# Re-phasing the SP and GpSimd programs by half a batch, and moving the hi/lo split of the aggregation operand later on ScalarE and VectorE

A Trainium2 kernel in raw Bass, reviewed for correctness before it was run.

## The reference

~~~python
import numpy as np
import jax
import jax.numpy as jnp
def _softmax(x, axis=-1):
    return jax.nn.softmax(x, axis=axis)
def _gelu(x):
    return jax.nn.gelu(x, approximate=True)
def _silu(x):
    return jax.nn.silu(x)
def _sigmoid(x):
    return jax.nn.sigmoid(x)
def _layernorm(x, axis=-1, eps=1e-05):
    m = jnp.mean(x, axis=axis, keepdims=True)
    v = jnp.var(x, axis=axis, keepdims=True)
    return (x - m) / jnp.sqrt(v + eps)
def _scatter_add(tgt, idx, src, axis=0):
    return tgt.at[idx].add(src)
def _segment_sum(src, seg, n):
    return jax.ops.segment_sum(src, seg, n)
kernel_name = 'mk_adj_resnorm_d2_adj_r2_a6e598'
def setup_inputs(seed: int=0):
    np.random.seed(seed)
    _w = jnp.asarray
    def _rec_inputs():
        import jax
        import jax.numpy as jnp
        _gk = jax.random.key(seed)
        x = -0.0003929 + 0.9999 * jax.random.normal(jax.random.fold_in(_gk, 1), (8, 1024, 128), jnp.float32)
        _w = (1.0 + jnp.arange(1024, dtype=jnp.float32)) ** (-0.5)
        _w = _w / _w.mean()
        _pij = jnp.clip(0.015625 * _w[:, None] * _w[None, :], 0.0, 1.0)
        _a = jax.random.uniform(jax.random.fold_in(_gk, 2), (8, 1024, 1024)) < _pij
        _af = _a.astype(jnp.float32)
        adj = _af
        return (x, adj)
    x, adj = _rec_inputs()
    def _L0_gnn_setup():
        import jax, jax.numpy as jnp
        import numpy as np
        NEG = 9000000000000000.0
        key = jax.random.key(seed)
        ks = jax.random.split(key, 7)
        B, N, DIN, H, DOUT = (128, 256, 128, 128, 128)
        x = jax.random.normal(ks[0], (B, N, DIN), dtype=jnp.float32)
        mask = (jax.random.uniform(ks[1], (B, N, N)) > 0.5).astype(jnp.float32)
        def lin(k, fan_in, fan_out):
            kw, kb = jax.random.split(k)
            bound = 1.0 / np.sqrt(fan_in)
            W = jax.random.uniform(kw, (fan_in, fan_out), minval=-bound, maxval=bound, dtype=jnp.float32)
            b = jax.random.uniform(kb, (fan_out,), minval=-bound, maxval=bound, dtype=jnp.float32)
            return (W, b)
        Wv, bv = lin(ks[2], DIN, H)
        Wk, bk = lin(ks[3], DIN, H)
        Wq, bq = lin(ks[4], DIN, H)
        Wo, bo = lin(ks[5], H, DOUT)
        return {'x': x, 'mask': mask, 'Wv': Wv, 'bv': bv, 'Wk': Wk, 'bk': bk, 'Wq': Wq, 'bq': bq, 'Wo': Wo, 'bo': bo}
    _L0_gnn_all = _L0_gnn_setup()
    _L0_gnn_in = {k: v for k, v in _L0_gnn_all.items() if k in ('Wv', 'bv', 'Wk', 'bk', 'Wq', 'bq', 'Wo', 'bo')}
    del _L0_gnn_all
    def _L1_gnn_setup():
        import jax, jax.numpy as jnp
        import numpy as np
        B, N, D = (2, 2048, 128)
        key = jax.random.key(seed)
        ks = jax.random.split(key, 6)
        return {'hidden': jax.random.normal(ks[0], (B, N, D), dtype=jnp.float32), 'mask': jax.random.uniform(ks[1], (B, N, N), dtype=jnp.float32), 'W_w': jax.random.normal(ks[2], (D, D), dtype=jnp.float32) * 0.05, 'W_b': jax.random.normal(ks[3], (D,), dtype=jnp.float32) * 0.05, 'a_w': jax.random.normal(ks[4], (2 * D,), dtype=jnp.float32) * 0.05, 'a_b': jax.random.normal(ks[5], (1,), dtype=jnp.float32) * 0.05}
    _L1_gnn_all = _L1_gnn_setup()
    _L1_gnn_in = {k: v for k, v in _L1_gnn_all.items() if k in ('W_w', 'W_b', 'a_w', 'a_b')}
    del _L1_gnn_all
    return {'x': x, 'adj': adj, 'L0_gnn_Wv': _L0_gnn_in['Wv'], 'L0_gnn_bv': _L0_gnn_in['bv'], 'L0_gnn_Wk': _L0_gnn_in['Wk'], 'L0_gnn_bk': _L0_gnn_in['bk'], 'L0_gnn_Wq': _L0_gnn_in['Wq'], 'L0_gnn_bq': _L0_gnn_in['bq'], 'L0_gnn_Wo': _L0_gnn_in['Wo'], 'L0_gnn_bo': _L0_gnn_in['bo'], 'L1_gnn_W_w': _L1_gnn_in['W_w'], 'L1_gnn_W_b': _L1_gnn_in['W_b'], 'L1_gnn_a_w': _L1_gnn_in['a_w'], 'L1_gnn_a_b': _L1_gnn_in['a_b']}
def reference(x, adj, L0_gnn_Wv, L0_gnn_bv, L0_gnn_Wk, L0_gnn_bk, L0_gnn_Wq, L0_gnn_bq, L0_gnn_Wo, L0_gnn_bo, L1_gnn_W_w, L1_gnn_W_b, L1_gnn_a_w, L1_gnn_a_b):
    import jax
    import jax.numpy as jnp
    def _L0_gnn_ref(x, mask, Wv, bv, Wk, bk, Wq, bq, Wo, bo):
        import jax, jax.numpy as jnp
        import numpy as np
        NEG = 9000000000000000.0
        v = jax.nn.relu(jnp.einsum('bnd,dh->bnh', x, Wv) + bv)
        q = jax.nn.relu(jnp.einsum('bnd,dh->bnh', x, Wq) + bq)
        k = jax.nn.relu(jnp.einsum('bnd,dh->bnh', x, Wk) + bk)
        scores = jnp.einsum('bnh,bmh->bnm', q, k)
        att = jax.nn.softmax(scores * mask - NEG * (1.0 - mask), axis=2)
        out = jnp.einsum('bnm,bmh->bnh', att, v)
        out = jax.nn.relu(jnp.einsum('bnh,ho->bno', out, Wo) + bo)
        return out
    def _L1_gnn_ref(hidden, mask, W_w, W_b, a_w, a_b):
        import jax, jax.numpy as jnp
        import numpy as np
        B, N, D = (2, 2048, 128)
        h = jnp.einsum('bnd,ed->bne', hidden, W_w) + W_b
        Dh = h.shape[-1]
        a1, a2 = (a_w[:Dh], a_w[Dh:])
        e = h @ a1
        f = h @ a2
        logits = e[:, :, None] + f[:, None, :] + a_b[0]
        u = mask * jnp.exp(logits)
        a = u / jnp.sum(u, axis=2, keepdims=True)
        h_prime = jnp.einsum('bnm,bmd->bnd', a, h)
        return h_prime
    x = _layernorm(x + _L0_gnn_ref(x, adj, L0_gnn_Wv, L0_gnn_bv, L0_gnn_Wk, L0_gnn_bk, L0_gnn_Wq, L0_gnn_bq, L0_gnn_Wo, L0_gnn_bo), axis=-1)
    x = _layernorm(x + _L1_gnn_ref(x, adj, L1_gnn_W_w, L1_gnn_W_b, L1_gnn_a_w, L1_gnn_a_b), axis=-1)
    return x
_drawn_inputs = setup_inputs
def setup_inputs(seed=0):
    import zlib
    import numpy as np
    out = dict(_drawn_inputs(seed))
    spreads = {}
    factors = {'L0_gnn_bv': 4.866, 'L0_gnn_bk': 8.0, 'L0_gnn_bq': 8.0}
    for name, (base, spread) in spreads.items():
        noise = np.random.default_rng([zlib.crc32(name.encode()), seed]).standard_normal(out[name].shape)
        drawn = base * np.exp(spread * noise) if base else spread * noise
        out[name] = jnp.asarray(drawn.astype(out[name].dtype))
    for name, factor in factors.items():
        out[name] = (out[name] * factor).astype(out[name].dtype)
    return out
~~~

## The kernel before

This version passed the check below.

~~~python
from contextlib import ExitStack
import concourse.bass as bass
from concourse import mybir
F32 = mybir.dt.float32
F32R = mybir.dt.float32r
BF16 = mybir.dt.bfloat16
ACT = mybir.ActivationFunctionType
ALU = mybir.AluOpType
AX_X = mybir.AxisListType.X
EPS = 1e-5
PENALTY = float(2 ** 53)
def resnorm_kernel(nc, x, adj, Wv, bv, Wk, bk, Wq, bq, Wo, bo, Ww, Wb, aw, ab, out):
    B, N, D = x.shape
    P = 128
    T = N // P
    HALF = N // 2
    TH = T // 2
    PAIR = 2 * P
    E1 = D + 2
    G1 = D + 1
    RING = 2
    LOADS = 12
    assert D == P and T == 8 and B % 2 == 0 and B >= 4
    with ExitStack() as ctx:
        def sb(name, shape, dt=F32):
            return ctx.enter_context(nc.sbuf_tensor(name, shape, dt))
        def psum(name):
            return ctx.enter_context(nc.psum_tensor(name, [P, 512], F32))
        def sem(name):
            return ctx.enter_context(nc.semaphore(name))
        adj_in = sb("adj_in", [P, RING, N])
        penalty = [sb(f"penalty{p}", [P, T, N], BF16) for p in range(2)]
        adj_t = sb("adj_t", [P, T, N], F32R)
        prob = [sb(f"prob{p}", [P, N]) for p in range(2)]
        prob_th = [sb(f"prob_th{p}", [P, T, PAIR], F32R) for p in range(2)]
        prob_tl = [sb(f"prob_tl{p}", [P, T, PAIR], F32R) for p in range(2)]
        qh, ql, kh, kl = (sb(n, [P, N], F32R) for n in ("qh", "ql", "kh", "kl"))
        qf = sb("qf", [P, N])
        kvf = sb("kvf", [P, N])
        xth, xtl = sb("xth", [P, N], F32R), sb("xtl", [P, N], F32R)
        vh, vl = sb("vh", [P, T, D], F32R), sb("vl", [P, T, D], F32R)
        avh, avl = sb("avh", [P, N], F32R), sb("avl", [P, N], F32R)
        x_in = [sb(f"x_in{p}", [P, T, D]) for p in range(2)]
        x1 = sb("x1", [P, T, D])
        h = sb("h", [P, T, E1])
        g = sb("g", [P, T, 2, G1], F32R)
        gs = sb("gs", [P, T, G1])
        out_sb = sb("out_sb", [P, T, D])
        ident = sb("ident", [P, P])
        ident16 = sb("ident16", [P, P], BF16)
        wqh, wql, wkh, wkl, wvh, wvl, woh, wol = (
            sb(n, [P, D], F32R) for n in ("wqh", "wql", "wkh", "wkl", "wvh", "wvl", "woh", "wol"))
        w1h, w1l = sb("w1h", [P, E1], F32R), sb("w1l", [P, E1], F32R)
        bv_row, bo_row, h_bias = sb("bv_row", [P, D]), sb("bo_row", [P, D]), sb("h_bias", [P, E1])
        cols = sb("cols", [P, 8])
        BQ, BK, A1, A2, WB, AB = range(6)
        neg_max = sb("neg_max", [P, T])
        row_sum = [sb(f"row_sum{p}", [P, T]) for p in range(2)]
        inv_sum = sb("inv_sum", [P, T])
        ef = sb("ef", [P, T, 2])
        den, inv_den, scale1 = (sb(n, [P, T]) for n in ("den", "inv_den", "scale1"))
        stat0, stat1 = sb("stat0", [P, T, 6]), sb("stat1", [P, T, 6])
        mv0, mv1 = sb("mv0", [P, T, 2]), sb("mv1", [P, T, 2])
        var0, var1, rstd0, rstd1 = (sb(n, [P, T]) for n in ("var0", "var1", "rstd0", "rstd1"))
        minus_half = sb("minus_half", [P, T])
        raw = [x1[:, j, :] for j in range(5)]
        w1f = gs[:, 0:2, :].rearrange("p a b -> p (a b)")[:, 0:E1]
        wb_wide = out_sb[:, 0, :]
        rhs1 = gs[:, 2:4, :].rearrange("p a b -> p (a b)")[:, 0:E1]
        s_ps = ctx.enter_context(nc.psum_tensor("s_ps", [P, 2, HALF], F32))
        pt_ps = [psum(f"pt_ps{k}") for k in range(2)]
        av_ps = psum("av_ps")
        m_ps = [psum(f"m_ps{k}") for k in range(2)]
        at_ps = psum("at_ps")
        at16 = at_ps[:, :].bitcast(BF16).rearrange("p (c n) -> p c n", n=P)
        w_in = sem("w_in")
        ident_ok, raw_ok, w_ok, set_full, set_ok = (sem(n) for n in ("ident_ok", "raw_ok", "w_ok", "set_full", "set_ok"))
        adj_arrived = [sem(f"adj_arrived{r}") for r in range(RING)]
        x_arrived = [sem(f"x_arrived{p}") for p in range(2)]
        out_free = sem("out_free")
        penalty_done = sem("penalty_done")
        adjt_full, adjt_done = sem("adjt_full"), sem("adjt_done")
        xt_full, xth_done, xtl_done = sem("xt_full"), sem("xth_done"), sem("xtl_done")
        q_full, q_evac, k_full, k_evac = (sem(n) for n in ("q_full", "q_evac", "k_full", "k_evac"))
        qh_done, ql_done, kh_done, kl_done = (sem(n) for n in ("qh_done", "ql_done", "kh_done", "kl_done"))
        v_full, v_evac, vh_done, vl_done = (sem(n) for n in ("v_full", "v_evac", "vh_done", "vl_done"))
        s_full, z_done, p_done = sem("s_full"), sem("z_done"), sem("p_done")
        pt_full, pth_done, ptl_done = sem("pt_full"), sem("pth_done"), sem("ptl_done")
        av_full, avh_done, avl_done = sem("av_full"), sem("avh_done"), sem("avl_done")
        inv_done = sem("inv_done")
        o_full, o_evac, y_done = (sem(n) for n in ("o_full", "o_evac", "y_done"))
        stat0_done, mv0_done, var0_done, rstd0_done, x1_done = (
            sem(n) for n in ("stat0_done", "mv0_done", "var0_done", "rstd0_done", "x1_done"))
        x1t_full, x1th_done, x1tl_done = sem("x1t_full"), sem("x1th_done"), sem("x1tl_done")
        h_full, h_evac = sem("h_full"), sem("h_evac")
        ef_done, g_done, gh_done, gl_done = (sem(n) for n in ("ef_done", "g_done", "gh_done", "gl_done"))
        agg_full, agg_done = sem("agg_full"), sem("agg_done")
        den_done, inv_den_done, scale1_done = (sem(n) for n in ("den_done", "inv_den_done", "scale1_done"))
        f_mul, f_add = sem("f_mul"), sem("f_add")
        stat1_done, mv1_done, var1_done, rstd1_done, centred, out_done = (
            sem(n) for n in ("stat1_done", "mv1_done", "var1_done", "rstd1_done", "centred", "out_done"))
        passed = sem("passed")
        x_dram = x.rearrange("b (t p) d -> b p t d", p=P)
        out_dram = out.rearrange("b (t p) d -> b p t d", p=P)
        adj_dram = adj.rearrange("b (t p) m -> b t p m", p=P)
        def batch(dram, b):
            return dram[bass.ds(b, 1)].squeeze(0)
        def is_first(b, i=0):
            return isinstance(b, int) and b == 0 and i == 0
        def half(ap, k):
            return ap[:, k * HALF:(k + 1) * HALF]
        def blk(ap, i):
            return ap[:, i * P:(i + 1) * P]
        def over(ap, n):
            return ap.unsqueeze(2).broadcast_to([P, ap.shape[1], n])
        def rows(ap, n):
            return ap.unsqueeze(1).broadcast_to([P, n, ap.shape[1]])
        def in_order(eng, head, rest, tail):
            head()
            rest(0, 0, False, True)
            with eng.Fori(0, (B - 2) // 2) as k:
                rest(2 * k + 1, 1, True, True)
                rest(2 * k + 2, 0, True, True)
            rest(B - 1, (B - 1) % 2, True, False)
            tail()
        def stand_alone(eng):
            eng.sem_inc(passed, 1)
        block = ctx.enter_context(nc.Block())
        @block.sync
        def _(sp):
            def load_x(b, p, prev):
                if prev:
                    sp.wait_ge(y_done, 2 * (b - 1))
                sp.dma_start(x_in[p][:, :, :], batch(x_dram, b)).then_inc(x_arrived[p], 16)
            def load_adj(b, i, first=False):
                if not first:
                    sp.wait_ge(penalty_done, T * b + i - RING + 1)
                sp.dma_start(adj_in[:, i % RING, :], batch(adj_dram, b)[i]).then_inc(adj_arrived[i % RING], 16)
            def store(b):
                sp.wait_ge(out_done, b + 1)
                sp.dma_start(batch(out_dram, b), out_sb[:, :, :]).then_inc(out_free, 16)
            def head():
                load_x(0, 0, False)
                weights = ((raw[0], Wq), (raw[1], Wk), (raw[2], Wv), (raw[3], Wo), (raw[4], Ww))
                for dst, src in weights:
                    sp.dma_start(dst, src).then_inc(w_in, 16)
                with nc.allow_non_contiguous_dma(reason="a few vectors, once"):
                    for c, vec in ((BQ, bq), (BK, bk), (WB, Wb)):
                        sp.dma_start(cols[:, c:c + 1], vec.unsqueeze(1)).then_inc(w_in, 16)
                    sp.dma_start(cols[:, A1:A2 + 1], aw.rearrange("(c p) -> p c", c=2)).then_inc(w_in, 16)
                sp.dma_start(cols[:, AB:AB + 1], ab.partition_broadcast(P)).then_inc(w_in, 16)
                sp.dma_start(bv_row[:, :], bv.partition_broadcast(P)).then_inc(w_in, 16)
                sp.dma_start(bo_row[:, :], bo.partition_broadcast(P)).then_inc(w_in, 16)
                for i in range(T):
                    load_adj(0, i, i < RING)
            def rest(b, p, prev, nxt):
                if nxt:
                    load_x(b + 1, 1 - p, prev)
                    for i in range(T):
                        load_adj(b + 1, i)
                if prev:
                    store(b - 1)
            def tail():
                store(B - 1)
                sp.wait_ge(out_free, 16 * (B + 1))
            in_order(sp, head, rest, tail)
        @block.gpsimd
        def _(pool):
            gp = nc.gpsimd
            def convert(b, i, p, used):
                if used:
                    pool.wait_ge(adjt_done, T * (b - 2) + i + 1)
                pool.wait_ge(adj_arrived[i % RING], 16 * ((T // RING) * b + i // RING + 1))
                stand_alone(pool)
                gp.tensor_scalar(penalty[p][:, i, :], adj_in[:, i % RING, :], -PENALTY, PENALTY,
                                 ALU.mult, ALU.add).then_inc(penalty_done, 1)
            def rstd(b, mv, var, rstd, mv_done, var_done, rstd_done):
                pool.wait_ge(mv_done, T * (b + 1))
                stand_alone(pool)
                gp.tensor_scalar(var[:, :], mv[:, :, 1], EPS, None, ALU.add).then_inc(var_done, 1)
                pool.wait_ge(var_done, b + 1)
                gp.tensor_tensor(rstd[:, :], var[:, :], minus_half[:, :], ALU.pow).then_inc(rstd_done, 1)
            def weigh(b):
                pool.wait_ge(ef_done, b + 1)
                gp.tensor_tensor(h[:, :, 0:D], h[:, :, 0:D], over(ef[:, :, 1], D), ALU.mult).then_inc(g_done, 1)
                gp.tensor_copy(h[:, :, D:G1], ef[:, :, 1:2]).then_inc(g_done, 1)
            def residual1(b):
                pool.wait_ge(scale1_done, b + 1)
                gp.tensor_tensor(gs[:, :, 0:D], gs[:, :, 0:D], over(scale1[:, :], D), ALU.mult).then_inc(f_mul, 1)
                pool.wait_ge(f_mul, b + 1)
                gp.tensor_tensor(gs[:, :, 0:D], gs[:, :, 0:D], x1[:, :, :], ALU.add).then_inc(f_add, 1)
            def norm1(b):
                rstd(b, mv1, var1, rstd1, mv1_done, var1_done, rstd1_done)
                pool.wait_ge(out_free, 16 * (b + 1))
                gp.tensor_tensor(out_sb[:, :, :], gs[:, :, 0:D], over(mv1[:, :, 0], D), ALU.subtract).then_inc(centred, 1)
                pool.wait_ge(centred, b + 1)
                pool.wait_ge(rstd1_done, b + 1)
                gp.tensor_tensor(out_sb[:, :, :], out_sb[:, :, :], over(rstd1[:, :], D), ALU.mult).then_inc(out_done, 1)
            def head():
                gp.memset(ident[:, :], 1.0).then_inc(ident_ok, 1)
                pool.wait_ge(ident_ok, 1)
                gp.affine_select(out=ident[:, :], in_=ident[:, :], compare_op=ALU.is_equal, fill=0.0, base=0,
                                 pattern=[[-1, P]], channel_multiplier=1).then_inc(ident_ok, 1)
                gp.memset(minus_half[:, :], -0.5).then_inc(out_free, 16)
                pool.wait_ge(ident_ok, 2)
                gp.tensor_copy(ident16[:, :], ident[:, :]).then_inc(ident_ok, 1)
                for i in range(T):
                    convert(0, i, 0, False)
            def rest(b, p, prev, nxt):
                if nxt:
                    for i in range(4):
                        convert(b + 1, i, 1 - p, prev)
                if prev:
                    weigh(b - 1)
                if nxt:
                    convert(b + 1, 4, 1 - p, prev)
                    convert(b + 1, 5, 1 - p, prev)
                if prev:
                    residual1(b - 1)
                if nxt:
                    convert(b + 1, 6, 1 - p, prev)
                    convert(b + 1, 7, 1 - p, prev)
                rstd(b, mv0, var0, rstd0, mv0_done, var0_done, rstd0_done)
                if prev:
                    norm1(b - 1)
            def tail():
                weigh(B - 1)
                residual1(B - 1)
                norm1(B - 1)
            in_order(pool, head, rest, tail)
        @block.scalar
        def _(act):
            sc = nc.scalar
            def probs(b, i, p):
                act.wait_ge(z_done, T * b + i + 1)
                sc.activation(prob[i % 2][:, :], prob[i % 2][:, :], ACT.Exp, bias=neg_max[:, i:i + 1], scale=-1.0,
                              accum_out=row_sum[p][:, i:i + 1]).then_inc(p_done, 1)
            def prob_hi(b, i):
                n = i // 2
                if not (isinstance(b, int) and 4 * b + n - 1 <= 0):
                    act.wait_ge(av_full, (T // 2) * b + n - 1)
                for k in range(2):
                    act.wait_ge(pt_full, 2 * (T * b + i) + k + 1)
                    sc.activation(prob_th[n % 2][:, k * TH:(k + 1) * TH, (i % 2) * P:(i % 2 + 1) * P],
                                  pt_ps[k][:, :].rearrange("p (c n) -> p c n", n=P), ACT.Copy).then_inc(pth_done, 1)
            def adj_back(b, i):
                act.wait_ge(adjt_full, T * b + i + 1)
                sc.activation(adj_t[:, :, i * P:(i + 1) * P], at16, ACT.Copy, bias=1.0,
                              scale=-1.0 / PENALTY).then_inc(adjt_done, 1)
            def av_hi(b, n):
                act.wait_ge(av_full, (T // 2) * b + n + 1)
                sc.activation(avh[:, n * PAIR:(n + 1) * PAIR], av_ps[:, 0:PAIR], ACT.Copy).then_inc(avh_done, 1)
            def both_hi(b, full, done):
                for k in range(2):
                    act.wait_ge(full, 2 * b + k + 1)
                    sc.activation(half(xth, k), m_ps[k][:, :], ACT.Copy).then_inc(done, 1)
            def q_out(b):
                for k in range(2):
                    act.wait_ge(q_full, 2 * b + k + 1)
                    sc.activation(half(qf, k), m_ps[k][:, :], ACT.Relu, bias=cols[:, BQ:BQ + 1]).then_inc(q_evac, 1)
                for k in range(2):
                    act.wait_ge(q_evac, 2 * b + k + 1)
                    sc.activation(half(qh, k), half(qf, k), ACT.Copy, scale=-1.0).then_inc(qh_done, 1)
            def k_out(b, prev):
                if prev:
                    act.wait_ge(vl_done, 2 * b)
                for k in range(2):
                    act.wait_ge(k_full, 2 * b + k + 1)
                    sc.activation(half(kvf, k), m_ps[k][:, :], ACT.Relu, bias=cols[:, BK:BK + 1]).then_inc(k_evac, 1)
                for k in range(2):
                    act.wait_ge(k_evac, 2 * b + k + 1)
                    sc.activation(half(kh, k), half(kvf, k), ACT.Copy).then_inc(kh_done, 1)
            def v_hi(b):
                for k in range(2):
                    act.wait_ge(v_evac, 2 * b + k + 1)
                    sc.activation(vh[:, k * TH:(k + 1) * TH, :], half(kvf, k).rearrange("p (t d) -> p t d", d=D),
                                  ACT.Relu).then_inc(vh_done, 1)
            def exp_ef(b):
                act.wait_ge(h_evac, (T // 2) * (b + 1))
                sc.activation(ef[:, :, :], h[:, :, D:E1], ACT.Exp).then_inc(ef_done, 1)
            def g_hi(b):
                act.wait_ge(g_done, 2 * (b + 1))
                sc.activation(g[:, :, 0, :], h[:, :, 0:G1], ACT.Copy).then_inc(gh_done, 1)
            def start(b, p, prev, cur):
                if cur:
                    probs(b, 0, p)
                if prev:
                    av_hi(b - 1, 3)
                    adj_back(b - 1, 0)
                if cur:
                    prob_hi(b, 0)
                    probs(b, 1, p)
                    v_hi(b)
                if prev:
                    adj_back(b - 1, 1)
                if cur:
                    prob_hi(b, 1)
                    probs(b, 2, p)
                if prev:
                    adj_back(b - 1, 2)
                if cur:
                    prob_hi(b, 2)
                    probs(b, 3, p)
                    av_hi(b, 0)
                if prev:
                    adj_back(b - 1, 3)
                if cur:
                    prob_hi(b, 3)
                    probs(b, 4, p)
                if prev:
                    adj_back(b - 1, 4)
            def rest(b, p, prev, nxt):
                prob_hi(b, 4)
                probs(b, 5, p)
                if prev:
                    both_hi(b - 1, x1t_full, x1th_done)
                av_hi(b, 1)
                if prev:
                    adj_back(b - 1, 5)
                prob_hi(b, 5)
                probs(b, 6, p)
                if prev:
                    exp_ef(b - 1)
                if nxt:
                    both_hi(b + 1, xt_full, xth_done)
                if prev:
                    adj_back(b - 1, 6)
                    g_hi(b - 1)
                probs(b, 7, p)
                if nxt:
                    q_out(b + 1)
                if prev:
                    adj_back(b - 1, 7)
                if nxt:
                    k_out(b + 1, True)
                av_hi(b, 2)
                prob_hi(b, 6)
                prob_hi(b, 7)
                start(b + 1, 1 - p, True, nxt)
            def head():
                both_hi(0, xt_full, xth_done)
                act.wait_ge(w_in, 16 * LOADS)
                q_out(0)
                k_out(0, False)
                start(0, 0, False, True)
            def tail():
                both_hi(B - 1, x1t_full, x1th_done)
                exp_ef(B - 1)
                g_hi(B - 1)
                for i in range(5, T):
                    adj_back(B - 1, i)
            in_order(act, head, rest, tail)
        @block.vector
        def _(dve):
            v = nc.vector
            def mask_max(b, i, p):
                dve.wait_ge(s_full, T * b + i + 1)
                dve.wait_ge(penalty_done, T * b + i + 1)
                if not (isinstance(b, int) and T * b + i < 2):
                    dve.wait_ge(pt_full, 2 * (T * b + i - 1))
                stand_alone(dve)
                v.tensor_tensor_reduce(out=prob[i % 2][:, :], in0=s_ps[:, :, :].rearrange("p a n -> p (a n)"),
                                       in1=penalty[p][:, i, :], scale=1.0, scalar=3e38, op0=ALU.add, op1=ALU.min,
                                       accum_out=neg_max[:, i:i + 1]).then_inc(z_done, 1)
            def prob_lo(b, i):
                n = i // 2
                for k in range(2):
                    at = (slice(None), slice(k * TH, (k + 1) * TH), slice((i % 2) * P, (i % 2 + 1) * P))
                    dve.wait_ge(pth_done, 2 * (T * b + i) + k + 1)
                    v.tensor_tensor(prob_tl[n % 2][at], pt_ps[k][:, :].rearrange("p (c n) -> p c n", n=P),
                                    prob_th[n % 2][at].bitcast(F32), ALU.subtract).then_inc(ptl_done, 1)
            def av_lo(b, n):
                dve.wait_ge(avh_done, (T // 2) * b + n + 1)
                at = slice(n * PAIR, (n + 1) * PAIR)
                v.tensor_tensor(avl[:, at], av_ps[:, 0:PAIR], avh[:, at].bitcast(F32), ALU.subtract).then_inc(avl_done, 1)
            def both_lo(b, hi_done, done):
                for k in range(2):
                    dve.wait_ge(hi_done, 2 * b + k + 1)
                    v.tensor_tensor(half(xtl, k), m_ps[k][:, :], half(xth, k).bitcast(F32), ALU.subtract).then_inc(done, 1)
            def qk_lo(b):
                for k in range(2):
                    dve.wait_ge(qh_done, 2 * b + k + 1)
                    v.scalar_tensor_tensor(out=half(ql, k), in0=half(qf, k), scalar=-1.0, in1=half(qh, k).bitcast(F32),
                                           op0=ALU.mult, op1=ALU.subtract).then_inc(ql_done, 1)
                for k in range(2):
                    dve.wait_ge(kh_done, 2 * b + k + 1)
                    v.tensor_tensor(half(kl, k), half(kvf, k), half(kh, k).bitcast(F32), ALU.subtract).then_inc(kl_done, 1)
            def v_out(b):
                dve.wait_ge(kl_done, 2 * (b + 1))
                for k in range(2):
                    dve.wait_ge(v_full, 2 * b + k + 1)
                    v.tensor_tensor(half(kvf, k).rearrange("p (t d) -> p t d", d=D),
                                    m_ps[k][:, :].rearrange("p (t d) -> p t d", d=D),
                                    rows(bv_row[:, :], TH), ALU.add).then_inc(v_evac, 1)
            def v_lo(b):
                for k in range(2):
                    dve.wait_ge(vh_done, 2 * b + k + 1)
                    v.scalar_tensor_tensor(out=vl[:, k * TH:(k + 1) * TH, :].rearrange("p t d -> p (t d)"), in0=half(kvf, k), scalar=0.0,
                                           in1=vh[:, k * TH:(k + 1) * TH, :].rearrange("p t d -> p (t d)").bitcast(F32), op0=ALU.max,
                                           op1=ALU.subtract).then_inc(vl_done, 1)
            def o_out(b, p):
                dve.wait_ge(p_done, T * (b + 1))
                v.reciprocal(inv_sum[:, :], row_sum[p][:, :]).then_inc(inv_done, 1)
                dve.wait_ge(inv_done, b + 1)
                if not (isinstance(b, int) and b == 0):
                    dve.wait_ge(f_add, b)
                for j in range(T):
                    k = j // TH
                    if j % TH == 0:
                        dve.wait_ge(o_full, 2 * b + k + 1)
                    v.scalar_tensor_tensor(out=x1[:, j, :], in0=blk(m_ps[k], j % TH), scalar=inv_sum[:, j:j + 1],
                                           in1=bo_row[:, :], op0=ALU.mult, op1=ALU.add).then_inc(o_evac, 1)
            def stats(b, src, stat, mv, stat_done, mv_done):
                for j in range(T):
                    v.bn_stats(stat[:, j, :], src[:, j, 0:D]).then_inc(stat_done, 1)
                for j in range(T):
                    if j == 0:
                        dve.wait_ge(stat_done, T * (b + 1))
                        stand_alone(dve)
                    v.bn_aggr(mv[:, j, :], stat[:, j, :]).then_inc(mv_done, 1)
            def residual0(b, p):
                for k in range(2):
                    y = x1[:, k * TH:(k + 1) * TH, :].rearrange("p t d -> p (t d)")
                    dve.wait_ge(o_evac, T * b + (k + 1) * TH)
                    v.scalar_tensor_tensor(out=y, in0=y, scalar=0.0,
                                           in1=x_in[p][:, k * TH:(k + 1) * TH, :].rearrange("p t d -> p (t d)"),
                                           op0=ALU.max, op1=ALU.add).then_inc(y_done, 1)
                dve.wait_ge(y_done, 2 * (b + 1))
                stats(b, x1, stat0, mv0, stat0_done, mv0_done)
            def norm0(b):
                dve.wait_ge(rstd0_done, b + 1)
                for j in range(T):
                    v.tensor_scalar(x1[:, j, :], x1[:, j, :], mv0[:, j, 0:1], rstd0[:, j:j + 1],
                                    ALU.subtract, ALU.mult).then_inc(x1_done, 1)
            def h_out(b):
                for u in range(T // 2):
                    dve.wait_ge(h_full, (T // 2) * b + u + 1)
                    v.tensor_tensor(h[:, 2 * u:2 * u + 2, :],
                                    m_ps[u % 2][:, 0:2 * E1].rearrange("p (t e) -> p t e", e=E1),
                                    rows(h_bias[:, :], 2), ALU.add).then_inc(h_evac, 1)
            def g_lo(b):
                dve.wait_ge(gh_done, b + 1)
                v.tensor_tensor(g[:, :, 1, :], h[:, :, 0:G1], g[:, :, 0, :].bitcast(F32), ALU.subtract).then_inc(gl_done, 1)
            def agg_out(b, i):
                dve.wait_ge(agg_full, T * b + i + 1)
                v.tensor_reduce(gs[:, i, :], m_ps[i % 2][:, 0:2 * G1].rearrange("p (a e) -> p e a", a=2),
                                AX_X, ALU.add).then_inc(agg_done, 1)
            def scale_out(b):
                dve.wait_ge(agg_done, T * (b + 1))
                v.tensor_tensor(den[:, :], gs[:, :, D], ef[:, :, 0], ALU.mult).then_inc(den_done, 1)
                dve.wait_ge(den_done, b + 1)
                v.reciprocal(inv_den[:, :], den[:, :]).then_inc(inv_den_done, 1)
                dve.wait_ge(inv_den_done, b + 1)
                v.tensor_tensor(scale1[:, :], inv_den[:, :], ef[:, :, 0], ALU.mult).then_inc(scale1_done, 1)
            def stats1(b):
                dve.wait_ge(f_add, b + 1)
                stats(b, gs, stat1, mv1, stat1_done, mv1_done)
            def start(b, p, prev, cur, prev2):
                if cur:
                    mask_max(b, 0, p)
                if prev:
                    av_lo(b - 1, 3)
                if prev2:
                    scale_out(b - 2)
                if cur:
                    mask_max(b, 1, p)
                    prob_lo(b, 0)
                    v_out(b)
                    mask_max(b, 2, p)
                    v_lo(b)
                    prob_lo(b, 1)
                if prev:
                    o_out(b - 1, 1 - p)
                if cur:
                    mask_max(b, 3, p)
                    prob_lo(b, 2)
                    av_lo(b, 0)
                if prev:
                    residual0(b - 1, 1 - p)
                if cur:
                    mask_max(b, 4, p)
                    prob_lo(b, 3)
                if prev2:
                    stats1(b - 2)
                if prev:
                    norm0(b - 1)
            def rest(b, p, prev, nxt):
                mask_max(b, 5, p)
                prob_lo(b, 4)
                if prev:
                    both_lo(b - 1, x1th_done, x1tl_done)
                av_lo(b, 1)
                mask_max(b, 6, p)
                prob_lo(b, 5)
                if prev:
                    h_out(b - 1)
                if nxt:
                    both_lo(b + 1, xth_done, xtl_done)
                mask_max(b, 7, p)
                if prev:
                    g_lo(b - 1)
                if nxt:
                    qk_lo(b + 1)
                av_lo(b, 2)
                prob_lo(b, 6)
                prob_lo(b, 7)
                if prev:
                    for i in range(T):
                        agg_out(b - 1, i)
                start(b + 1, 1 - p, True, nxt, prev)
            def head():
                dve.wait_ge(w_in, 16 * LOADS)
                v.tensor_copy(wb_wide, cols[:, WB:WB + 1].broadcast_to([P, P])).then_inc(raw_ok, 1)
                dve.wait_ge(raw_ok, 1)
                dve.wait_ge(ident_ok, 2)
                for k, hi in enumerate((wqh, wkh, wvh, woh)):
                    v.tensor_copy(hi[:, :], raw[k]).then_inc(w_ok, 1)
                v.tensor_copy(rhs1[:, 0:D], ident[:, :]).then_inc(w_ok, 1)
                v.tensor_copy(rhs1[:, D:E1], cols[:, A1:A2 + 1]).then_inc(w_ok, 1)
                dve.wait_ge(w_ok, 6)
                for k, (hi, lo) in enumerate(((wqh, wql), (wkh, wkl), (wvh, wvl), (woh, wol))):
                    v.tensor_tensor(lo[:, :], raw[k], hi[:, :].bitcast(F32), ALU.subtract).then_inc(set_ok, 1)
                both_lo(0, xth_done, xtl_done)
                dve.wait_ge(set_full, 2)
                v.tensor_copy(w1f, m_ps[0][:, 0:E1]).then_inc(set_ok, 1)
                v.tensor_copy(h_bias[:, :], m_ps[1][:, 0:E1]).then_inc(set_ok, 1)
                dve.wait_ge(set_ok, 6)
                v.tensor_copy(w1h[:, :], w1f).then_inc(set_ok, 1)
                v.tensor_scalar(h_bias[:, D:D + 1], h_bias[:, D:D + 1], cols[:, AB:AB + 1], None,
                                ALU.add).then_inc(set_ok, 1)
                dve.wait_ge(set_ok, 8)
                v.tensor_tensor(w1l[:, :], w1f, w1h[:, :].bitcast(F32), ALU.subtract).then_inc(set_ok, 1)
                qk_lo(0)
                start(0, 0, False, True, False)
            def tail():
                both_lo(B - 1, x1th_done, x1tl_done)
                h_out(B - 1)
                g_lo(B - 1)
                for i in range(T):
                    agg_out(B - 1, i)
                scale_out(B - 1)
                stats1(B - 1)
            in_order(dve, head, rest, tail)
        @block.tensor
        def _(pe):
            def product(dst, lhs, rhs, done=None):
                (lh, ll), (rh, rl) = lhs, rhs
                pe.matmul(dst, lh, rh, start=True, stop=False)
                pe.matmul(dst, lh, rl, start=False, stop=False)
                return pe.matmul(dst, ll, rh, start=False, stop=True)
            def scores(b, i):
                if i == 0:
                    pe.wait_ge(ql_done, 2 * (b + 1))
                    pe.wait_ge(kl_done, 2 * (b + 1))
                if not (isinstance(b, int) and T * b + i == 0):
                    pe.wait_ge(z_done, T * b + i)
                for k in range(2):
                    last = product(s_ps[:, k, :], (blk(qh, i), blk(ql, i)), (half(kh, k), half(kl, k)))
                last.then_inc(s_full, 1)
            def transpose_p(b, i):
                pe.wait_ge(p_done, T * b + i + 1)
                for k in range(2):
                    if not (isinstance(b, int) and T * b + i == 0):
                        pe.wait_ge(ptl_done, 2 * (T * b + i) + k - 1)
                    for c in range(TH):
                        last = pe.transpose(blk(pt_ps[k], c), blk(prob[i % 2], k * TH + c), ident[:, :])
                    last.then_inc(pt_full, 1)
            def attend(b, n):
                if n == 0:
                    pe.wait_ge(vl_done, 2 * (b + 1))
                pe.wait_ge(ptl_done, 2 * (T * b + 2 * n + 2))
                if not (isinstance(b, int) and 4 * b + n == 0):
                    pe.wait_ge(avl_done, (T // 2) * b + n)
                for c in range(T):
                    first, end = c == 0, c == T - 1
                    pe.matmul(av_ps[:, 0:PAIR], vh[:, c, :], prob_th[n % 2][:, c, :], start=first, stop=False)
                    pe.matmul(av_ps[:, 0:PAIR], vh[:, c, :], prob_tl[n % 2][:, c, :], start=False, stop=False)
                    last = pe.matmul(av_ps[:, 0:PAIR], vl[:, c, :], prob_th[n % 2][:, c, :], start=False, stop=end)
                last.then_inc(av_full, 1)
            def transpose_adj(b, i, p):
                pe.wait_ge(penalty_done, T * b + i + 1)
                if not (isinstance(b, int) and T * b + i == 0):
                    pe.wait_ge(adjt_done, T * b + i)
                for c in range(T):
                    last = pe.transpose(at16[:, c, :], blk(penalty[p][:, i, :], c), ident16[:, :])
                last.then_inc(adjt_full, 1)
            def project_v(b):
                pe.wait_ge(xtl_done, 2 * (b + 1))
                for k in range(2):
                    if isinstance(b, int) and b < 2:
                        pe.wait_ge(k_evac, 2 * b + k + 1)
                    else:
                        pe.wait_ge(agg_done, T * (b - 2) + 6 + k + 1)
                    for c in range(TH):
                        t = k * TH + c
                        last = product(blk(m_ps[k], c), (blk(xth, t), blk(xtl, t)), (wvh[:, :], wvl[:, :]))
                    last.then_inc(v_full, 1)
            def project_out(b, nxt):
                pe.wait_ge(avl_done, (T // 2) * (b + 1))
                for k in range(2):
                    if nxt:
                        pe.wait_ge(v_evac, 2 * (b + 1) + k + 1)
                    else:
                        pe.wait_ge(agg_done, T * (b - 1) + 6 + k + 1)
                    for c in range(TH):
                        t = k * TH + c
                        last = product(blk(m_ps[k], c), (blk(avh, t), blk(avl, t)), (woh[:, :], wol[:, :]))
                    last.then_inc(o_full, 1)
            def transpose_x1(b):
                pe.wait_ge(x1_done, T * (b + 1))
                for k in range(2):
                    pe.wait_ge(o_evac, T * b + (k + 1) * TH)
                    for c in range(TH):
                        last = pe.transpose(blk(m_ps[k], c), x1[:, k * TH + c, :], ident[:, :])
                    last.then_inc(x1t_full, 1)
            def project_h(b):
                pe.wait_ge(x1tl_done, 2 * (b + 1))
                for u in range(T // 2):
                    if u >= 2:
                        pe.wait_ge(h_evac, (T // 2) * b + u - 1)
                    for c in range(2):
                        t = 2 * u + c
                        last = product(m_ps[u % 2][:, c * E1:(c + 1) * E1], (blk(xth, t), blk(xtl, t)),
                                       (w1h[:, :], w1l[:, :]))
                    last.then_inc(h_full, 1)
            def transpose_x(b, p, prev):
                if isinstance(b, int):
                    pe.wait_ge(x_arrived[p], 16 * (b // 2 + 1))
                else:
                    pe.wait_ge(x_arrived[p], 8 * (b - p) + 16)
                for k in range(2):
                    if prev:
                        pe.wait_ge(h_evac, (T // 2) * (b - 2) + 2 + k + 1)
                    elif b == 1:
                        pe.wait_ge(v_evac, k + 1)
                    for c in range(TH):
                        last = pe.transpose(blk(m_ps[k], c), x_in[p][:, k * TH + c, :], ident[:, :])
                    last.then_inc(xt_full, 1)
            def aggregate(b, i, free, n):
                if i == 0:
                    pe.wait_ge(gl_done, b + 1)
                pe.wait_ge(adjt_done, T * b + i + 1)
                pe.wait_ge(free, n)
                for c in range(T):
                    last = pe.matmul(m_ps[i % 2][:, 0:2 * G1], adj_t[:, c, i * P:(i + 1) * P],
                                     g[:, c, :, :].rearrange("p a e -> p (a e)"), start=(c == 0), stop=(c == T - 1))
                last.then_inc(agg_full, 1)
            def project_q(b):
                pe.wait_ge(xtl_done, 2 * (b + 1))
                for k in range(2):
                    product(m_ps[k][:, :], (wqh[:, :], wql[:, :]), (half(xth, k), half(xtl, k))).then_inc(q_full, 1)
            def project_k(b):
                for k in range(2):
                    pe.wait_ge(q_evac, 2 * b + k + 1)
                    product(m_ps[k][:, :], (wkh[:, :], wkl[:, :]), (half(xth, k), half(xtl, k))).then_inc(k_full, 1)
            def start(b, p, prev, cur):
                if cur:
                    scores(b, 0)
                if prev:
                    attend(b - 1, 3)
                    transpose_adj(b - 1, 0, 1 - p)
                if cur:
                    scores(b, 1)
                    transpose_p(b, 0)
                    project_v(b)
                if prev:
                    transpose_adj(b - 1, 1, 1 - p)
                if cur:
                    scores(b, 2)
                if prev:
                    project_out(b - 1, cur)
                if cur:
                    transpose_p(b, 1)
                if prev:
                    transpose_adj(b - 1, 2, 1 - p)
                if cur:
                    scores(b, 3)
                    transpose_p(b, 2)
                    attend(b, 0)
                if prev:
                    transpose_adj(b - 1, 3, 1 - p)
                if cur:
                    scores(b, 4)
                    transpose_p(b, 3)
                if prev:
                    transpose_adj(b - 1, 4, 1 - p)
            def rest(b, p, prev, nxt):
                scores(b, 5)
                transpose_p(b, 4)
                attend(b, 1)
                if prev:
                    transpose_x1(b - 1)
                    transpose_adj(b - 1, 5, 1 - p)
                scores(b, 6)
                transpose_p(b, 5)
                if prev:
                    project_h(b - 1)
                if nxt:
                    transpose_x(b + 1, 1 - p, prev)
                if prev:
                    transpose_adj(b - 1, 6, 1 - p)
                scores(b, 7)
                if nxt:
                    project_q(b + 1)
                if prev:
                    transpose_adj(b - 1, 7, 1 - p)
                if nxt:
                    project_k(b + 1)
                attend(b, 2)
                transpose_p(b, 6)
                transpose_p(b, 7)
                if prev:
                    for i in range(T):
                        if i >= 2:
                            aggregate(b - 1, i, agg_done, T * (b - 1) + i - 1)
                        elif nxt:
                            aggregate(b - 1, i, k_evac, 2 * (b + 1) + i + 1)
                        else:
                            aggregate(b - 1, i, h_evac, (T // 2) * (b - 1) + 2 + i + 1)
                start(b + 1, 1 - p, True, nxt)
            def head():
                pe.wait_ge(ident_ok, 3)
                transpose_x(0, 0, False)
                pe.wait_ge(w_ok, 6)
                pe.wait_ge(xtl_done, 2)
                pe.matmul(m_ps[0][:, 0:E1], raw[4], rhs1, start=True, stop=True).then_inc(set_full, 1)
                pe.matmul(m_ps[1][:, 0:E1], wb_wide, rhs1, start=True, stop=True).then_inc(set_full, 1)
                pe.wait_ge(set_ok, 9)
                project_q(0)
                project_k(0)
                start(0, 0, False, True)
            def tail():
                transpose_x1(B - 1)
                project_h(B - 1)
                for i in range(5, T):
                    transpose_adj(B - 1, i, 1)
                for i in range(T):
                    if i < 2:
                        aggregate(B - 1, i, h_evac, (T // 2) * (B - 1) + 2 + i + 1)
                    else:
                        aggregate(B - 1, i, agg_done, T * (B - 1) + i - 1)
            in_order(pe, head, rest, tail)
_INS = ["x", "adj", "L0_gnn_Wv", "L0_gnn_bv", "L0_gnn_Wk", "L0_gnn_bk", "L0_gnn_Wq", "L0_gnn_bq", "L0_gnn_Wo",
        "L0_gnn_bo", "L1_gnn_W_w", "L1_gnn_W_b", "L1_gnn_a_w", "L1_gnn_a_b"]
def kernel(**inputs):
    import numpy as _np
    import concourse.bacc as _bacc
    from concourse.bass_utils import run_bass_kernel_spmd as _run
    nc = _bacc.Bacc("TRN2", target_bir_lowering=False, num_devices=1)
    arrays, args = {}, []
    for name in _INS:
        a = _np.ascontiguousarray(inputs[name])
        arrays[f"in_{name}_dram"] = a
        args.append(nc.dram_tensor(f"in_{name}_dram", a.shape, mybir.dt.from_np(a.dtype), kind="ExternalInput").ap())
    args.append(nc.dram_tensor("out_dram", inputs["x"].shape, F32, kind="ExternalOutput").ap())
    resnorm_kernel(nc, *args)
    r = _run(nc, [arrays], core_ids=[0])
    return r.results[0]["out_dram"]
~~~

## The change

The three compute engines run a software pipeline in which the tail of batch b-1 and the last normalisation of batch b-2 overlap batch b. The change gives SP and GpSimd their own `batch_pass` order, so that penalty conversion, `residual1`, `rstd`, `norm1` and `weigh` are queued in the order in which their inputs appear. Penalty tiles for the next batch are then no longer held up behind late work. `g_hi` and `g_lo` move behind the query/key work of the next batch, so that neither ScalarE nor VectorE stalls on `weigh`.

~~~diff
--- before.py
+++ after.py
@@ -152,19 +152,29 @@
                 sp.dma_start(bv_row[:, :], bv.partition_broadcast(P)).then_inc(w_in, 16)
                 sp.dma_start(bo_row[:, :], bo.partition_broadcast(P)).then_inc(w_in, 16)
                 for i in range(T):
                     load_adj(0, i, i < RING)
-            def rest(b, p, prev, nxt):
-                if nxt:
-                    load_x(b + 1, 1 - p, prev)
-                    for i in range(T):
+            def batch_pass(b, p, prev2, nxt):
+                if nxt:
+                    for i in range(T - 3):
                         load_adj(b + 1, i)
-                if prev:
-                    store(b - 1)
-            def tail():
-                store(B - 1)
-                sp.wait_ge(out_free, 16 * (B + 1))
-            in_order(sp, head, rest, tail)
+                    load_x(b + 1, 1 - p, not (isinstance(b, int) and b == 0))
+                if prev2:
+                    store(b - 2)
+                if nxt:
+                    for i in range(T - 3, T):
+                        load_adj(b + 1, i)
+            head()
+            batch_pass(0, 0, False, True)
+            batch_pass(1, 1, False, True)
+            with sp.Fori(1, (B - 2) // 2) as k:
+                batch_pass(2 * k, 0, True, True)
+                batch_pass(2 * k + 1, 1, True, True)
+            batch_pass(B - 2, 0, True, True)
+            batch_pass(B - 1, 1, True, False)
+            store(B - 2)
+            store(B - 1)
+            sp.wait_ge(out_free, 16 * (B + 1))
         @block.gpsimd
         def _(pool):
             gp = nc.gpsimd
             def convert(b, i, p, used):
@@ -205,30 +215,43 @@
                 pool.wait_ge(ident_ok, 2)
                 gp.tensor_copy(ident16[:, :], ident[:, :]).then_inc(ident_ok, 1)
                 for i in range(T):
                     convert(0, i, 0, False)
-            def rest(b, p, prev, nxt):
-                if nxt:
-                    for i in range(4):
+            def batch_pass(b, p, prev, prev2, nxt):
+                if nxt:
+                    convert(b + 1, 0, 1 - p, prev)
+                if prev2:
+                    residual1(b - 2)
+                if nxt:
+                    for i in (1, 2, 3):
                         convert(b + 1, i, 1 - p, prev)
                 if prev:
+                    rstd(b - 1, mv0, var0, rstd0, mv0_done, var0_done, rstd0_done)
+                if nxt:
+                    convert(b + 1, 4, 1 - p, prev)
+                if prev2:
+                    norm1(b - 2)
+                if nxt:
+                    convert(b + 1, 5, 1 - p, prev)
+                if prev:
                     weigh(b - 1)
-                if nxt:
-                    convert(b + 1, 4, 1 - p, prev)
-                    convert(b + 1, 5, 1 - p, prev)
-                if prev:
-                    residual1(b - 1)
                 if nxt:
                     convert(b + 1, 6, 1 - p, prev)
                     convert(b + 1, 7, 1 - p, prev)
-                rstd(b, mv0, var0, rstd0, mv0_done, var0_done, rstd0_done)
-                if prev:
-                    norm1(b - 1)
-            def tail():
-                weigh(B - 1)
-                residual1(B - 1)
-                norm1(B - 1)
-            in_order(pool, head, rest, tail)
+            head()
+            batch_pass(0, 0, False, False, True)
+            batch_pass(1, 1, True, False, True)
+            with pool.Fori(1, (B - 2) // 2) as k:
+                batch_pass(2 * k, 0, True, True, True)
+                batch_pass(2 * k + 1, 1, True, True, True)
+            batch_pass(B - 2, 0, True, True, True)
+            batch_pass(B - 1, 1, True, True, False)
+            residual1(B - 2)
+            rstd(B - 1, mv0, var0, rstd0, mv0_done, var0_done, rstd0_done)
+            norm1(B - 2)
+            weigh(B - 1)
+            residual1(B - 1)
+            norm1(B - 1)
         @block.scalar
         def _(act):
             sc = nc.scalar
             def probs(b, i, p):
@@ -324,9 +347,8 @@
                 if nxt:
                     both_hi(b + 1, xt_full, xth_done)
                 if prev:
                     adj_back(b - 1, 6)
-                    g_hi(b - 1)
                 probs(b, 7, p)
                 if nxt:
                     q_out(b + 1)
                 if prev:
@@ -334,8 +356,10 @@
                 if nxt:
                     k_out(b + 1, True)
                 av_hi(b, 2)
                 prob_hi(b, 6)
+                if prev:
+                    g_hi(b - 1)
                 prob_hi(b, 7)
                 start(b + 1, 1 - p, True, nxt)
             def head():
                 both_hi(0, xt_full, xth_done)
@@ -496,14 +520,14 @@
                     h_out(b - 1)
                 if nxt:
                     both_lo(b + 1, xth_done, xtl_done)
                 mask_max(b, 7, p)
-                if prev:
-                    g_lo(b - 1)
                 if nxt:
                     qk_lo(b + 1)
                 av_lo(b, 2)
                 prob_lo(b, 6)
+                if prev:
+                    g_lo(b - 1)
                 prob_lo(b, 7)
                 if prev:
                     for i in range(T):
                         agg_out(b - 1, i)
~~~

## The check

The check is the build for the chip, then a run in the instruction-level simulator with its race detector on. The run must end, and the outputs must be finite and agree with the reference within bounds. The ways it can end:

A. it passes
B. a data race: two accesses to the same memory (SBUF, PSUM or DRAM) that nothing orders, a PSUM bank conflict among them
C. a semaphore race: a wait that different increments can meet, or an increment or clear that is not ordered with a wait and can change what the wait sees
D. deadlock or hang: instructions wait on each other for ever, whether the build finds the cycle, the simulator stops, or the run times out
E. NaN or inf turns up in an output or on the way
F. wrong values: finite, but they differ from the reference by more than the check allows
G. a read of memory that was never written or still holds another tile's data, or an access out of bounds
H. the build refuses the kernel: no space, an operand or instruction that the hardware rules do not allow, or a check of the builder such as low-precision accumulation
I. the chip stops the program with an error

## The review, before the run

The riskiest part is a wait cycle created by the new GpSimd and SP orders. Next come buffers whose reuse was ordered only through GpSimd program order.

**Trip counts, B = 8.** `Fori(1, 3)` gives k = 1, 2, so b = 2..5, and passes 0, 1, 6 and 7 are unrolled.
- `convert`: head does 0, passes 0..6 do 1..7.
- `rstd` on mv0 and `weigh`: passes 1..7 do 0..6, the tail does 7.
- `residual1` and `norm1`: passes 2..7 do 0..5, the tail does 6 and 7.
- `store`: passes 2..7 do 0..5, then 6 and 7.
- `load_x`: head does 0, passes 0..6 do 1..7.

Every counter therefore ends where its waits expect. `out_free` ends at 16 + 8·16 = 144 = 16·(B+1).

**Deadlock, GpSimd pass b against `start(b)` and `rest(b)`.**
- `convert(b+1,0)` needs `adj_back(b-1,0)`, early in `start(b)`.
- `residual1(b-2)` needs `scale_out(b-2)`, which VectorE runs before `o_out(b-1)`. That `o_out` waits `f_add >= b-1`, which this `residual1` supplies.
- `convert(b+1,3)` needs `adj_back(b-1,3)`. That needs `mask_max(b,3)`, which is behind `o_out(b-1)`; `f_add` is already given.
- `rstd(b-1)` needs `residual0(b-1)`. It feeds `norm0(b-1)`, the last step of `start(b)`.
- `norm1(b-2)` needs `stats1(b-2)`, placed before `norm0(b-1)`.
- `convert(b+1,5)` needs `transpose_x1(b-1)` to have passed on PE. That needs `norm0(b-1)`, whose `rstd` is queued earlier.
- `weigh(b-1)` needs `exp_ef(b-1)`, which comes before the moved `g_hi`.

**Deadlock, SP.** `load_adj(b+1,4)` waits for `convert(b+1,2)`. `load_x(b+1)` waits `y_done >= 2b`, met in `start(b)`. `store(b-2)` waits for `norm1(b-2)`, queued before the `convert(b+1,5)` that needs the following load. No cycle.

**Deadlock, tail.** `residual1(6)` releases `o_out(7)`. `rstd(7)` needs only `residual0(7)`. `norm1(6)` needs `stats1(6)`, which precedes `norm0(7)`. No cycle.

**Moved g_hi and g_lo.** `prob_lo(b,6)` precedes `g_lo(b-1)`. `transpose_p(b,7)` asks at most `ptl_done >= 16b+14`, which `prob_lo(b,6)` meets. `prob_hi(b,6)` does not depend on `g_lo`. `aggregate(b-1,0)` still waits `gl_done`, so the later position is safe. `h` is held longer, but `h_out(b)` waits `h_full`, which PE raises in `project_h(b)` after the `gl_done` wait of `aggregate(b-1,0)`.

**gs.** This buffer deserves the least trust: nothing waits directly on `norm1` before `agg_out` overwrites it. The path is `norm1(b-2)`, with its `centred` wait, then `weigh(b-1)`, `g_done`, `gh_done`, `gl_done`, `agg_full`, `agg_out(b-1)`. Every pass keeps `norm1(b-2)` before `weigh(b-1)`, and the tail keeps `norm1(B-2)` before `weigh(B-1)`.

**Other buffers.**
- `x1`: `residual1(b-2)` reads it before `o_out(b-1)`, by `f_add`.
- `scale1` and `mv1`: `stats1` waits `f_add`, and each `residual1` follows the previous `norm1`.
- `mv0`, `var0`, `rstd0`: `norm0(b-1)` waits `rstd0_done` before `residual0(b)` writes `mv0`.
- `ef`: `scale_out(b-2)` precedes `h_out(b-1)`, which precedes `exp_ef(b-1)`.
- `out_sb`: `norm1` waits `out_free`, so one store is in flight at a time.
- `penalty`: each `convert` keeps its `adjt_done` wait; `used` is false only for batches 0 and 1.
- `adj_in`: ring waits are unchanged, with one load in flight per `adj_arrived` semaphore.
- `x_in`: only batches 0 and 1 skip the `y_done` wait, and each is its slot's first use.

**PSUM.** The moved instructions do not touch PSUM. `m_ps`, `pt_ps`, `av_ps` and `at_ps` keep their explicit waits.

**Build and numerics.** No shape, dtype or operand changed. Loop expressions such as `2*k - 2` start at 0 because k starts at 1. The arithmetic per batch is identical.

Chances: A 91%, B 3%, C 1%, D 3%, E 0.3%, F 0.7%, G 0.3%, H 0.5%, I 0.2%.

Forecast: A

## The result

The version passed the check.

## An earlier try

An earlier version of this change deadlocked:

~~~text
DeadlockException: Deadlock detected!
simulate(): machine quiescent with 19 timeline(s) still parked — deadlock:
  core 0 I-1093: parked on DeviceAcquire { device: Engine { engine: Activation, component: WAIT_STAGE }, role: OTHER, parts: DeviceParts { mask: 65535, mode: 0 } }
  core 0 I-1093: parked on SemWait { wait: SyncWait { sync_type: semaphore, id: 130, ant_name: Some("z_done"), wait_mode: sem_ge_reg, wait_value: None, wait_reg: Some("Activation_tmp_1090") }, receive_overhead_ns: 8 }
  core 0 I-1095: parked on DeviceAcquire { device: Engine { engine: Activation, component: WAIT_STAGE }, role: OTHER, parts: DeviceParts { mask: 65535, mode: 0 } }
  core 0 I-3636: parked on DeviceAcquire { device: Engine { engine: PE, component: WAIT_STAGE }, role: OTHER, parts: DeviceParts { mask: 65535, mode: 0 } }
  core 0 I-3636: parked on SemWait { wait: SyncWait { sync_type: semaphore, id: 130, ant_name: Some("z_done"), wait_mode: sem_ge_reg, wait_value: None, wait_reg: Some("PE_tmp_3633") }, receive_overhead_ns: 29 }
  core 0 I-3637: parked on DeviceAcquire { device: Engine { engine: PE, component: WAIT_STAGE }, role: OTHER, parts: DeviceParts { mask: 65535, mode: 0 } }
[cut]
~~~

From that version to this one:

~~~diff
--- before.py
+++ after.py
@@ -155,9 +155,9 @@
                     load_adj(0, i, i < RING)
             def batch_pass(b, p, prev2, nxt):
                 if nxt:
-                    load_x(b + 1, 1 - p, not (isinstance(b, int) and b == 0))
                     for i in range(T - 3):
                         load_adj(b + 1, i)
+                    load_x(b + 1, 1 - p, not (isinstance(b, int) and b == 0))
                 if prev2:
                     store(b - 2)
                 if nxt:
~~~

## Which parts matter

Each of these was run through the same check:

- the change without its part at lines 156 to 166 (from `def rest(b, p, prev, nxt):`) of the kernel before: deadlocked ("DeadlockException: Deadlock detected! / simulate(): machine quiescent with 19 timeline(s) still parked — deadlock: /   core 0 I-1051: parked on DeviceAcquire { device: Engine { engine: Activation, component: WAIT_STAGE }, role: OTHER, parts: DeviceParts { mask: 65535, mode: 0 } }")

## Why

**The riskiest place is the SP queue against the GpSimd queue.** SP issues its waits in program order, so a load behind a blocked wait is not issued. In the passing version, batch pass b works as follows for 2 ≤ b ≤ B-2:

- GpSimd runs `convert(b + 1, 0, 1 - p, prev)` and then `residual1(b - 2)`. The convert needs `load_adj(b + 1, 0)` from SP.
- VectorE, in `start(b)`, reaches `o_out(b-1)` before `residual0(b-1)`. `o_out` waits with `dve.wait_ge(f_add, b)`, that is `f_add >= b-1`, which `residual1(b-2)` supplies.
- SP's `load_x(b+1)` waits with `sp.wait_ge(y_done, 2 * (b - 1))`, that is `y_done >= 2b`, which `residual0(b-1)` supplies.

With `load_adj(b+1, 0..4)` ahead of `load_x(b+1)`, the convert is fed, `residual1(b-2)` runs, `o_out` passes, `residual0` runs and `load_x` is released. The last of those five loads waits for `convert(b+1,2)`. Its `adj_back(b-1,2)` stands on ScalarE after `probs(b,2)`, whose `mask_max(b,2)` precedes `o_out(b-1)`.

**The earlier try decides this point.** It differs only in having `load_x` ahead of those loads. At b = 2 in code order:

- SP: `load_x(3)`, then `load_adj(3,0)`.
- GpSimd: `convert(3,0)`, then `residual1(0)`.
- VectorE: `o_out(1)`, then `mask_max(2,3)`, then `residual0(1)`.

`load_x(3)` waits for `residual0(1)`, which is behind `o_out(1)`. That waits for `residual1(0)`, behind `convert(3,0)`, which waits for a load behind `load_x(3)`. The cycle is closed.

With `mask_max(2,3)` held, `z_done` stays at 19. `probs(2,3)` and `scores(2,4)` both wait for 20. The log parks Activation and PE on `z_done` with register values, which fits a trip inside a loop. No SP, GpSimd or VectorE entry is printed, so the cycle is derived from the code.

**The run without the SP part** pairs the old SP order with the new GpSimd order and also deadlocked. The old SP order is blocked even earlier, by its store. Its `rest(1)` ends in `store(0)`, which waits for `norm1(0)`. GpSimd now holds `norm1(0)` in pass 2, behind `convert(3,0)`, whose load SP issues only in `rest(2)`, after `store(0)`. The old `load_x` position would close the first cycle as well. That run does not separate the two, and its printed line names neither.

**The split at `T - 3`.** `store(b-2)` waits for `norm1(b-2)`, which GpSimd queues after `convert(b+1,4)` and before `convert(b+1,5)`. Loads 0 to 4 must therefore precede the store. Leaving load 4 behind it would make the convert wait for the load, the load for the store, and the store for a `norm1` behind that convert (not run).

**`gs`.** `norm1(b-2)` reads it and then waits `centred` before `weigh(b-1)` is queued. From there `g_done`, `gh_done`, `gl_done` and `agg_full` lead to `agg_out(b-1)`, which overwrites it. Queuing `weigh(b-1)` first would remove that order (not run).

**`g_hi` and `g_lo`.** `transpose_p(b,7)` asks for at most `ptl_done >= 16b+14`, which `prob_lo(b,6)` reaches before `g_lo(b-1)`. `weigh(b-1)` depends on `exp_ef(b-1)` and, through `convert(b+1,5)`, on `adj_back(b-1,5)`. Both stand before `g_hi` on ScalarE. No run left this move out, so the evidence does not show whether the old position would also pass.

## On a chip

The pass settles order and values in the simulator but not whether the new phasing saves time on the chip. The Trainium skill's page "SBUF — State Buffer" says that VectorE and GpSimd share a port pair under an exclusive lock, so moving GpSimd work beside different VectorE work can shift the stalls; no timing from either kernel is shown.

## The review in hindsight

The forecast was right. Its SP paragraph rightly placed `store(b-2)` against "`norm1(b-2)`, queued before the `convert(b+1,5)` that needs the following load".

The proof has a real gap. "`convert(b+1,0)` needs `adj_back(b-1,0)`" names only one of its two waits; the other is `adj_arrived`, supplied by SP. "`load_x(b+1)` waits `y_done >= 2b`, met in `start(b)`" does not say that this point is reached only after `o_out(b-1)`, hence after `residual1(b-2)` and `convert(b+1,0)`.

Those links make the order of `load_adj` and `load_x` on SP essential. The earlier try, with only that order reversed, deadlocked, and as written the review's argument would have cleared it too.

The named place of least trust, `gs`, held. The runs shown put the danger in the SP queue; D as a whole got 3%.

## What to carry to other kernels

When one engine's program is re-phased, re-check the order of the queue that feeds it: here the old SP order deadlocked against the new GpSimd order. For each wait in an in-order load and store queue, list the loads and stores behind it, then follow the awaited increment back through every engine and see whether it needs one of those transfers. Count all the waits of a consumer, the arrival of its data included.
